# A change to a kernel

A Trainium2 kernel in raw Bass. Each change is traced through the code before it is run; then its result is given, and at the end why.

## The inputs

From the reference program:

~~~python
kernel_name = 'mk_xattn_ffn_d1_seqx_r4_f09b31'
~~~

The reference program's inputs, by name, type and shape:

~~~text
x: float32 [32, 128, 1024]
ctx_4096: float32 [32, 128, 1024]
L0_ffn_A: float32 [64, 16, 1024]
L0_ffn_B: float32 [64, 1024, 16]
L0_ffn_Wr: float32 [64, 1024]
~~~

## The kernel

This version passes the check below. Parts that the changes do not touch are left out, as marked.

~~~python
import concourse.bass as bass
from concourse import mybir
from contextlib import ExitStack
import numpy as np
L = 128
D = 1024
ROWS = 32
CH = 512
NT = CH // L
HALF = L // 2
TOPK = int(2 * np.log(L))
assert TOPK == 9
EXPERTS, RANK, CHOSEN = 64, 16, 16
KR_ALL = EXPERTS * RANK
SCALING = 32.0 / RANK
NC = D // L
AWC = KR_ALL + EXPERTS
GROUPS = ((0, 512), (512, 800), (800, AWC))
LN_EPS = 1e-5
TAKEN = -3.0e38
PLAIN = ("ident", "corr_inv")
SPLIT = ("even_fwd", "even_fwd_v", "odd_fwd", "odd_fwd_v", "even_inv", "odd_inv")
def constant_matrices():
# ... lines 24 to 42 stand in the diff
    odd_inv[HALF:] *= -1
    return dict(ident=np.eye(L), corr_inv=inv, even_fwd=even, even_fwd_v=even_v, odd_fwd=odd,
                odd_fwd_v=odd_v, even_inv=even_inv, odd_inv=odd_inv)
def high_part(a):
    f, e = np.frexp(a)
    return np.ldexp(np.rint(np.ldexp(f, 12)), e - 12)
def constant_arrays():
    m = constant_matrices()
    plain = np.concatenate([m[n] for n in PLAIN], 1).astype(np.float32)
    parts = []
# ... lines 53 to 59 stand in the diff
    fp32r = mybir.dt.float32r
    ALU = mybir.AluOpType
    ACT = mybir.ActivationFunctionType
    stack = ExitStack()
    with stack:
        def sb(name, shape, dt=fp32):
            return stack.enter_context(nc.sbuf_tensor(name, shape, dt))
        def sem(name):
            return stack.enter_context(nc.semaphore(name))
        aw = [sb(f"aw_{p}", [L, NC, AWC], fp32r) for p in ("hi", "lo")]
        bt = [sb(f"bt_{p}", [L, NC, D], fp32r) for p in ("hi", "lo")]
        plain = sb("plain", [L, len(PLAIN), L])
        split = sb("split", [L, 2 * len(SPLIT), L], fp32r)
        sign = sb("sign", [L, 1])
        ident = plain[:, 0, :]
        corr_inv = plain[:, 1, :]
# ... lines 76 to 82 stand in the diff
        qf = sb("qf", [L, CH])
        qs = sb("qs", [L, CH])
        ke_r = sb("ke_r", [L, 2, CH])
        ke_i = sb("ke_i", [L, 2, CH])
        ko_r = sb("ko_r", [L, CH])
        ko_i = sb("ko_i", [L, CH])
# ... lines 89 to 101 stand in the diff
        neg_max = sb("neg_max", [L, NT])
        next8 = sb("next8", [L, NT, 8])
        ninth = sb("ninth", [L, NT, 8])
        w_sum = sb("w_sum", [L, NT])
        w_inv = sb("w_inv", [L, NT])
        stats = sb("stats", [L, 2, 2, 6])
        mv = sb("mv", [L, 2, 2])
        rstd = sb("rstd", [L, 2])
        shift = sb("shift", [L, 2])
        minus_half = sb("minus_half", [L, 1])
        g8a = sb("g8a", [L, 8])
        g8b = sb("g8b", [L, 8])
        g_neg = sb("g_neg", [L, 1])
        g_rest = sb("g_rest", [L, EXPERTS])
        g_mark = sb("g_mark", [L, EXPERTS])
        g_exp = sb("g_exp", [L, EXPERTS])
        gate = sb("gate", [L, EXPERTS])
        g_sum = sb("g_sum", [L, 1])
        g_inv = sb("g_inv", [L, 1])
        out_scale = sb("out_scale", [L, 1])
        bank = [stack.enter_context(nc.psum_tensor(f"bank{b}", [L, 512], fp32)) for b in range(8)]
# ... lines 123 to 133 stand in the diff
        jobs += [(wr_t.rearrange("(c p) e -> p c e", p=L), aw[0][:, :, KR_ALL:], aw[1][:, :, KR_ALL:])]
        for src, dst in ((a_t, aw), (b_t, bt)):
            jobs += [(src[c * L:(c + 1) * L, n:n + CH], dst[0][:, c, n:n + CH], dst[1][:, c, n:n + CH])
                     for c in range(NC) for n in (0, CH)]
        PER_SLOT = -(-(len(jobs) - CONSTANTS) // 4)
        def staged(n):
            v = stage[n % 4]
            return v.rearrange("p (c e) -> p c e", e=EXPERTS) if n == CONSTANTS else v
        def jobs_of(i, s):
            first = CONSTANTS + (2 * i + s) * PER_SLOT
# ... lines 144 to 167 stand in the diff
            sem(n) for n in ("wt_mm", "q_mm", "ke_mm", "t_mm", "we_mm", "wo_mm", "corr_mm", "ko_mm", "out_mm",
                             "h_mm", "y_mm"))
        def after(eng, s, n):
            if not (isinstance(n, int) and n <= 0):
                eng.wait_ge(s, n)
        def alone(eng, s, n):
            if isinstance(n, int):
                eng.wait_ge(s, n)
                return
            with eng.register() as count:
                eng.reg_mov(count, n)
                n = eng.snap(count, min_val=1)
                eng.wait_ge(const_in, 32)
                eng.wait_ge(s, n)
        def iterations(eng, body):
            def peeled(i):
                body(i // 2, i % 2, i < ROWS, 1 <= i <= ROWS, i >= 2, i + 1 < ROWS)
            for i in (0, 1):
                peeled(i)
            with eng.Fori(1, ROWS // 2 - 1) as m:
                body(m, 0, True, True, True, True)
                body(m, 1, True, True, True, True)
            for i in range(ROWS - 2, ROWS + 2):
                peeled(i)
        block = stack.enter_context(nc.Block())
        @block.sync
        def _(sp):
            sp.dma_start(plain[:, :, :], plain_c.rearrange("p (n l) -> p n l", l=L)).then_inc(const_in, 16)
            sp.dma_start(sign[:, :], sign_c).then_inc(const_in, 16)
            def stage_in(n):
                if n >= 4:
# ... lines 199 to 210 stand in the diff
            load_c(0, 1)
# ... lines 212 to 262 stand in the diff
                nc.tensor.matmul(dst, st[0], mv_[0], start=start, stop=False)
                nc.tensor.matmul(dst, st[0], mv_[1], start=False, stop=False)
                return nc.tensor.matmul(dst, st[1], mv_[0], start=False, stop=stop)
            def pair(t):
                return t[0][:, :], t[1][:, :]
            def transposes():
                for h in range(2):
                    for c in range(NC // 2):
                        last = nc.tensor.transpose(P_T[h][:, c * L:(c + 1) * L],
                                                   act_in[:, (4 * h + c) * L:(4 * h + c + 1) * L], ident)
                    last.then_inc(t_mm, 1)
            def h_group(g, j):
                lo, hi = GROUPS[g]
                for c in range(NC):
                    if g == 2 and c % 4 == 0:
                        pe.wait_ge(t_hi, 4 * j + c // 4 + 1)
                        pe.wait_ge(t_lo, 4 * j + c // 4 + 1)
                    last = three(P_H[g][:, 0:hi - lo], (t_op[0][:, c, :], t_op[1][:, c, :]),
                                 (aw[0][:, c, lo:hi], aw[1][:, c, lo:hi]), c == 0, c == NC - 1)
                last.then_inc(h_mm, 1)
            def y_half(h, j):
                for c in range(NC):
                    if h == 0 and c % 4 == 0:
                        pe.wait_ge(t_hi, 4 * j + c // 4 + 3)
                        pe.wait_ge(t_lo, 4 * j + c // 4 + 3)
                    last = three(P_Y[h][:, :], (t_op[0][:, c, :], t_op[1][:, c, :]),
                                 (bt[0][:, c, h * 512:(h + 1) * 512], bt[1][:, c, h * 512:(h + 1) * 512]),
                                 c == 0, c == NC - 1)
# ... lines 291 to 345 stand in the diff
                        last.then_inc(corr_mm, 1)
                        if not ffn:
# ... lines 348 to 364 stand in the diff
            def copy(dst, src):
                return nc.scalar.activation(dst, src, ACT.Copy)
            def norm(dst, src, n):
                return nc.scalar.activation(dst, src, ACT.Identity, bias=shift[:, n:n + 1], scale=rstd[:, n:n + 1])
            def split_c_hi(u, s, i):
# ... lines 370 to 388 stand in the diff
                for s in range(2):
# ... lines 390 to 395 stand in the diff
                            if h == 0:
                                if s == 0:
                                    after(act, y_mm, 2 * j)
                                else:
# ... lines 400 to 465 stand in the diff
                pool.wait_ge(c_hi, u + 1)
                tt(c_op[1][:, :], c32[:, s, :], c_op[0][:, :].bitcast(fp32), ALU.subtract).then_inc(c_lo, 1)
            def split_q_lo(u):
                pool.wait_ge(q_hi, u + 1)
                tt(q_op[1][:, :], qf[:, :], q_op[0][:, :].bitcast(fp32), ALU.subtract).then_inc(q_lo, 1)
            def scale_and_shift(n, row, ready, rooted, done):
                alone(pool, ready, row + 1)
                nc.gpsimd.tensor_scalar(rstd[:, n:n + 1], mv[:, n, 1:2], LN_EPS, 1.0, ALU.add, ALU.mult)\
                    .then_inc(rooted, 1)
                pool.wait_ge(rooted, 2 * row + 1)
                tt(rstd[:, n:n + 1], rstd[:, n:n + 1], minus_half[:, :], ALU.pow).then_inc(rooted, 1)
                alone(pool, rooted, 2 * row + 2)
                nc.gpsimd.tensor_scalar(shift[:, n:n + 1], mv[:, n, 0:1], -1.0, rstd[:, n:n + 1],
                                        ALU.mult, ALU.mult).then_inc(done, 1)
            scale_and_shift(0, 0, mv1, rstd1, ln1)
            split_c_lo(0, 0)
            split_q_lo(0)
            def body(m, k, att, back, ffn, more):
                i = 2 * m + k
                j = i - 2
                for s in range(2):
                    u = 2 * i + s
# ... lines 488 to 515 stand in the diff
                            .then_inc(w_ready, 1)
            iterations(pool, body)
        @block.vector
        def _(dve):
            tt = nc.vector.tensor_tensor
            stt = nc.vector.scalar_tensor_tensor
            def statistics(src, n, row, step, done):
                for h in range(2):
                    last = nc.vector.bn_stats(stats[:, n, h, :], src[:, h * 512:(h + 1) * 512])
                last.then_inc(step, 1)
                alone(dve, step, row + 1)
                nc.vector.bn_aggr(mv[:, n, :], stats[:, n, :, :]).then_inc(done, 1)
            def choose_delays(u, corr_):
                alone(dve, corr_mm, u + 1)
                for t in range(NT):
                    last = nc.vector.max(top8[:, t, :], corr_[:, t * L:(t + 1) * L])
                last.then_inc(top_step, 1)
                dve.wait_ge(top_step, 5 * u + 1)
                nc.vector.tensor_scalar(neg_max[:, :], top8[:, :, 0], -1.0, None, ALU.mult)
                for t in range(NT):
                    last = nc.vector.match_replace(rest[:, t, :], top8[:, t, :], corr_[:, t * L:(t + 1) * L], TAKEN)
                last.then_inc(marked8, 1)
                alone(dve, marked8, u + 1)
                for t in range(NT):
                    last = nc.vector.max(next8[:, t, :], rest[:, t, :])
                last.then_inc(top_step, 1)
# ... lines 542 to 544 left out
                for t in range(NT):
                    last = nc.vector.match_replace(rest[:, t, :], ninth[:, t, :], rest[:, t, :], TAKEN)
                last.then_inc(top_step, 1)
                dve.wait_ge(top_step, 5 * u + 4)
                dve.wait_ge(w_exp, u + 1)
                for t in range(NT):
                    last = stt(w[:, t, :], rest[:, t, :], TAKEN, w[:, t, :], ALU.is_equal, ALU.mult,
                               accum_out=w_sum[:, t:t + 1])
                last.then_inc(top_step, 1)
                dve.wait_ge(top_step, 5 * u + 5)
                nc.vector.reciprocal(w_inv[:, :], w_sum[:, :]).then_inc(w_summed, 1)
            def gate_h(g, j):
                lo, hi = GROUPS[g][0] // RANK, min(GROUPS[g][1], KR_ALL) // RANK
                dve.wait_ge(h_mm, 3 * j + 3 - g)
                tt(act_in[:, lo * RANK:hi * RANK].rearrange("p (e r) -> p e r", r=RANK),
                   P_H[g][:, 0:(hi - lo) * RANK].rearrange("p (e r) -> p e r", r=RANK),
                   gate[:, lo:hi].unsqueeze(2).broadcast_to([L, hi - lo, RANK]), ALU.mult).then_inc(gated, 1)
            def gates(j):
# ... lines 563 to 565 left out
                nc.vector.max(g8a[:, :], score).then_inc(gate_step, 1)
                dve.wait_ge(gate_step, 6 * j + 1)
                nc.vector.tensor_scalar(g_neg[:, :], g8a[:, 0:1], -1.0, None, ALU.mult)
                nc.vector.match_replace(g_rest[:, :], g8a[:, :], score, TAKEN).then_inc(gates_marked, 1)
                alone(dve, gates_marked, j + 1)
                nc.vector.max(g8b[:, :], g_rest[:, :]).then_inc(gate_step, 1)
                alone(dve, gate_step, 6 * j + 2)
                nc.vector.match_replace(g_mark[:, :], g8b[:, :], g_rest[:, :], TAKEN).then_inc(gate_step, 1)
                dve.wait_ge(gate_step, 6 * j + 3)
                dve.wait_ge(gate_exp, j + 1)
                stt(gate[:, :], g_mark[:, :], TAKEN, g_exp[:, :], ALU.is_equal, ALU.mult, accum_out=g_sum[:, :])\
                    .then_inc(gate_step, 1)
                dve.wait_ge(gate_step, 6 * j + 4)
# ... lines 579 to 599 stand in the diff
                            half = slice(4 * h, 4 * h + 4)
# ... lines 601 to 663 stand in the diff
    import concourse.bacc as _bacc
    from concourse import mybir as _mybir
    from concourse.bass_utils import run_bass_kernel_spmd as _run
    a = _np.asarray(L0_ffn_A)
    b = _np.asarray(L0_ffn_B)
    plain_c, split_c, sign_c = constant_arrays()
    arrays = {
        "x": _np.ascontiguousarray(x),
        "ctx": _np.ascontiguousarray(ctx_4096),
        "a_t": _np.ascontiguousarray(a.reshape(KR_ALL, D).T),
        "wr_t": _np.ascontiguousarray(_np.asarray(L0_ffn_Wr).T),
        "b_t": _np.ascontiguousarray(b.transpose(0, 2, 1).reshape(KR_ALL, D)),
        "plain_c": plain_c, "split_c": split_c, "sign_c": sign_c,
# ... lines 677 to 680 left out
    args.append(nc.dram_tensor("out", (ROWS, L, D), _mybir.dt.float32, kind="ExternalOutput").ap())
# ... lines 682 to 684 left out
~~~

## The check

Each version is built for the chip and then run in the instruction-level simulator with its race detector on. The run must end, and the outputs must be finite and agree with the reference within bounds. A version can fail by a data race, a semaphore race, a deadlock, NaN or inf, wrong values, a read of memory that it has not written, or a refusal by the build. The simulator fills memory that was never written with NaN and refuses most reads of bytes that still belong to an earlier tile.

## Change 1, to the kernel above

~~~diff
--- before.py
+++ after.py
@@ -24,19 +24,19 @@
     t = np.arange(L)
     k = np.arange(1, HALF)
     even = np.zeros((L, L))
-    even[:, 0] = 1.0
+    even[:, 0] = np.where(t % 2 == 0, 2.0, 0.0)
     even[:, 1:HALF] = np.cos(2 * np.pi * np.outer(t, k) / L)
-    even[:, HALF] = np.where(t % 2 == 0, 1.0, -1.0)
+    even[:, HALF] = np.where(t % 2 == 0, 0.0, 2.0)
     even[:, HALF + 1:] = -np.sin(2 * np.pi * np.outer(t, k) / L)
     even_v = even.copy()
-    even_v[L - 1, 0] += L
+    even_v[L - 1, [0, HALF]] += L
     theta = np.pi * (2 * np.arange(HALF) + 1) / L
     odd = np.concatenate([np.cos(np.outer(t, theta)), -np.sin(np.outer(t, theta))], 1)
     odd_v = odd.copy()
     odd_v[L - 1] -= odd.sum(0)
     inv = even.T * (2.0 / L)
-    inv[0] /= 2
-    inv[HALF] /= 2
+    inv[0] /= 8
+    inv[HALF] /= 8
     even_inv = inv / 2
     even_inv[HALF + 1:] *= -1
     odd_inv = odd.T / L
@@ -53,7 +53,7 @@
     for n in SPLIT:
         hi = high_part(m[n])
         parts += [hi, high_part(m[n] - hi)]
-    sign = np.where(np.arange(L) < HALF, 1.0, -1.0).astype(np.float32)[:, None]
+    sign = np.where(np.arange(L) <= HALF, 1.0, -1.0).astype(np.float32)[:, None]
     return plain, np.concatenate(parts, 1).astype(np.float32), sign
 def build(nc: bass.Bass, x, ctx, a_t, wr_t, b_t, plain_c, split_c, sign_c, out):
     fp32 = mybir.dt.float32
@@ -76,7 +76,7 @@
         def const(name):
             n = 2 * SPLIT.index(name)
             return split[:, n, :], split[:, n + 1, :]
-        xa = sb("xa", [L, 2, D])
+        xa = sb("xa", [L, D])
         c32 = sb("c32", [L, 2, CH])
         c_op = [sb(f"c_{p}", [L, CH], fp32r) for p in ("hi", "lo")]
         q_op = [sb(f"q_{p}", [L, CH], fp32r) for p in ("hi", "lo")]
@@ -89,13 +89,14 @@
         rest = sb("rest", [L, NT, L])
         w = sb("w", [L, NT, L])
         wt_op = [sb(f"wt_{p}", [L, CH], fp32r) for p in ("hi", "lo")]
-        ze_op = wt_op
+        ze_op = [sb(f"ze_{p}", [L, CH], fp32r) for p in ("hi", "lo")]
         zo_op = [sb(f"zo_{p}", [L, CH], fp32r) for p in ("hi", "lo")]
         we = sb("we", [L, CH])
         we_s = sb("we_s", [L, CH])
         wo = sb("wo", [L, CH])
         wo_s = sb("wo_s", [L, CH])
         res = sb("res", [L, 2, D])
+        y = sb("y", [L, D])
         act_in = sb("act_in", [L, D])
         t_op = [sb(f"t_{p}", [L, NC, L], fp32r) for p in ("hi", "lo")]
         top8 = sb("top8", [L, NT, 8])
@@ -123,11 +124,12 @@
         P_H = bank[0:3]
         P_Y = bank[0:2]
         P_T = bank[3:5]
-        P_KO = bank[3]
+        P_KO, P_WO = bank[3], bank[4]
         P_WT = P_WE = bank[5]
-        P_Q = P_WO = P_OUT = bank[6]
+        P_Q = bank[6]
+        P_OUT = (bank[0], bank[2])
         P_KE = P_CORR = bank[7]
-        stage = [act_in[:, 0:CH], act_in[:, CH:], res[:, 1, 0:CH], res[:, 1, CH:]]
+        stage = [y[:, 0:CH], y[:, CH:], res[:, 1, 0:CH], res[:, 1, CH:]]
         split_flat = split[:, :, :].rearrange("p n l -> p (n l)")
         jobs = [(split_c[:, n:n + CH], split_flat[:, n:n + CH], None) for n in range(0, 2 * len(SPLIT) * L, CH)]
         CONSTANTS = len(jobs)
@@ -144,24 +146,23 @@
             return range(first, min(first + PER_SLOT, len(jobs)))
         const_in = sem("const_in")
         staged_in = [sem(f"staged_in{n}") for n in range(4)]
-        x_in = [sem(f"x_in{p}") for p in range(2)]
+        x_in = sem("x_in")
+        res_in = [sem(f"res_in{p}") for p in range(2)]
         c_in = [sem(f"c_in{p}") for p in range(2)]
-        q_swapped, ke_doubled, ko_doubled = sem("q_swapped"), sem("ke_doubled"), sem("ko_doubled")
-        we_swapped, wo_swapped = sem("we_swapped"), sem("wo_swapped")
-        stored = [sem(f"stored{p}") for p in range(2)]
+        stored = sem("stored")
         zeroed = sem("zeroed")
         q_lo, c_lo, q_terms, e_terms, o_terms = (sem(n) for n in ("q_lo", "c_lo", "q_terms", "e_terms", "o_terms"))
-        ze_lo, zo_lo, w_ready, half_kept = (sem(n) for n in ("ze_lo", "zo_lo", "w_ready", "half_kept"))
+        ze, zo, ze_lo, zo_lo, w_ready = (sem(n) for n in ("ze", "zo", "ze_lo", "zo_lo", "w_ready"))
         ln1, ln2, rstd1, rstd2 = (sem(n) for n in ("ln1", "ln2", "rstd1", "rstd2"))
         hi_staged = sem("hi_staged")
-        q_hi, q_full, c_hi, wt_hi, q_out, ke_out, ko_out = (
-            sem(n) for n in ("q_hi", "q_full", "c_hi", "wt_hi", "q_out", "ke_out", "ko_out"))
-        t_hi, we_out, wo_out, ze_hi, zo_hi, w_exp, ln_out, gate_exp = (
-            sem(n) for n in ("t_hi", "we_out", "wo_out", "ze_hi", "zo_hi", "w_exp", "ln_out", "gate_exp"))
+        q_hi, c_hi, wt_hi, q_swapped, ke_r_out, ke_i_out, ko_out = (
+            sem(n) for n in ("q_hi", "c_hi", "wt_hi", "q_swapped", "ke_r_out", "ke_i_out", "ko_out"))
+        t_hi, we_swapped, wo_swapped, ze_hi, zo_hi, w_exp, ln_out, gate_exp = (
+            sem(n) for n in ("t_hi", "we_swapped", "wo_swapped", "ze_hi", "zo_hi", "w_exp", "ln_out", "gate_exp"))
         lo_staged = sem("lo_staged")
-        mv1, mv2, wt_lo, t_lo, zc, ze, zo, marked8, w_summed, x2 = (
-            sem(n) for n in ("mv1", "mv2", "wt_lo", "t_lo", "zc", "ze", "zo", "marked8", "w_summed", "x2"))
-        real_term, real_terms = sem("real_term"), sem("real_terms")
+        mv1, mv2, wt_lo, t_lo, zc, marked8, w_summed, x2 = (
+            sem(n) for n in ("mv1", "mv2", "wt_lo", "t_lo", "zc", "marked8", "w_summed", "x2"))
+        q_real, e_real, o_real = sem("q_real"), sem("e_real"), sem("o_real")
         gates_marked, gated, result = (sem(n) for n in ("gates_marked", "gated", "result"))
         ln1_step, ln2_step, top_step, gate_step = (sem(n) for n in ("ln1_step", "ln2_step", "top_step", "gate_step"))
         wt_mm, q_mm, ke_mm, t_mm, we_mm, wo_mm, corr_mm, ko_mm, out_mm, h_mm, y_mm = (
@@ -199,12 +200,12 @@
                     sp.wait_ge(hi_staged, n - 3)
                     after(sp, lo_staged, n - 3 - CONSTANTS)
                 sp.dma_start(staged(n), jobs[n][0]).then_inc(staged_in[n % 4], 16)
-            def load_x(row, k):
-                sp.dma_start(xa[:, k, :], x[bass.ds(row, 1), :, :].rearrange("a p d -> (a p) d")).then_inc(x_in[k], 16)
+            def row_of(t, row):
+                return t[bass.ds(row, 1), :, :].rearrange("a p d -> (a p) d")
             def load_c(row, s):
                 sp.dma_start(c32[:, s, :], ctx[bass.ds(row, 1), :, s * CH:(s + 1) * CH]
                              .rearrange("a p d -> (a p) d")).then_inc(c_in[s], 16)
-            load_x(0, 0)
+            sp.dma_start(xa[:, :], row_of(x, 0)).then_inc(x_in, 16)
             load_c(0, 0)
             for n in range(CONSTANTS):
                 stage_in(n)
@@ -212,51 +213,31 @@
             def body(m, k, att, back, ffn, more):
                 i = 2 * m + k
                 if isinstance(m, int):
-                    next_row, done_row = i + 1, i - 2
+                    next_row, last_row, done_row = i + 1, i - 1, i - 2
                 else:
-                    next_row, done_row = sp.snap(i + 1), sp.snap(i - 2)
+                    next_row, last_row, done_row = sp.snap(i + 1), sp.snap(i - 1), sp.snap(i - 2)
                 for s in range(2):
                     u = 2 * i + s
-                    v = u - 1
-                    if s == 1 and more:
-                        after(sp, x2, 2 * i)
-                        after(sp, half_kept, i)
-                        load_x(next_row, 1 - k)
-                    if att:
-                        sp.wait_ge(q_out, u + 1)
-                        after(sp, zc, u)
-                        sp.dma_start(qs[1:HALF, :], qf[HALF + 1:L, :]).then_inc(q_swapped, 16)
-                        sp.dma_start(qs[HALF + 1:L, :], qf[1:HALF, :]).then_inc(q_swapped, 16)
-                        sp.wait_ge(ke_out, u + 1)
-                        sp.dma_start(ke_r[HALF + 1:L, s, :], ke_r[1:HALF, s, :]).then_inc(ke_doubled, 16)
-                        sp.dma_start(ke_i[1:HALF, s, :], ke_i[HALF + 1:L, s, :]).then_inc(ke_doubled, 16)
-                    if (back if s == 0 else att):
-                        after(sp, ze, v)
-                        sp.wait_ge(we_out, v + 1)
-                        sp.dma_start(we_s[1:HALF, :], we[HALF + 1:L, :]).then_inc(we_swapped, 16)
-                        sp.dma_start(we_s[HALF + 1:L, :], we[1:HALF, :]).then_inc(we_swapped, 16)
-                        sp.wait_ge(wo_out, v + 1)
-                        after(sp, zo, v)
-                        sp.dma_start(wo_s[0:HALF, :], wo[HALF:L, :]).then_inc(wo_swapped, 16)
-                        sp.dma_start(wo_s[HALF:L, :], wo[0:HALF, :]).then_inc(wo_swapped, 16)
-                    if att and more:
-                        sp.wait_ge(c_hi, u + 1)
+                    if s == 0 and back:
+                        after(sp, result, 2 * i - 4)
+                        sp.dma_start(res[:, 1 - k, :], row_of(x, last_row)).then_inc(res_in[1 - k], 16)
+                    if more:
                         sp.wait_ge(c_lo, u + 1)
                         load_c(next_row, s)
-                    if att:
-                        sp.wait_ge(ko_out, u + 1)
-                        sp.dma_start(ko_r[HALF:L, :], ko_r[0:HALF, :]).then_inc(ko_doubled, 16)
-                        sp.dma_start(ko_i[0:HALF, :], ko_i[HALF:L, :]).then_inc(ko_doubled, 16)
+                    if s == 0 and more:
+                        sp.wait_ge(q_hi, 2 * i + 2)
+                        sp.dma_start(xa[:, :], row_of(x, next_row)).then_inc(x_in, 16)
                     if isinstance(m, int) and i < 2:
                         for n in jobs_of(i, s):
                             stage_in(n)
                     if s == 1 and ffn:
                         sp.wait_ge(result, 2 * (i - 1))
-                        sp.dma_start(out[bass.ds(done_row, 1), :, :].rearrange("a p d -> (a p) d"),
-                                     res[:, k, :]).then_inc(stored[k], 16)
+                        sp.dma_start(row_of(out, done_row), y[:, :]).then_inc(stored, 16)
+                if isinstance(m, int) and i == 1:
+                    sp.wait_ge(hi_staged, len(jobs))
+                    sp.wait_ge(lo_staged, len(jobs) - CONSTANTS)
             iterations(sp, body)
-            for k in range(2):
-                sp.wait_ge(stored[k], 16 * (ROWS // 2))
+            sp.wait_ge(stored, 16 * ROWS)
         @block.tensor
         def _(pe):
             def three(dst, st, mv_, start, stop):
@@ -291,55 +272,75 @@
                 last.then_inc(y_mm, 1)
             pe.wait_ge(const_in, 32)
             pe.wait_ge(hi_staged, CONSTANTS)
+            def start_unit(u):
+                pe.wait_ge(c_hi, u + 1)
+                pe.wait_ge(c_lo, u + 1)
+                after(pe, marked8, u)
+                after(pe, w_exp, u)
+                three(P_KE[:, :], const("even_fwd_v"), pair(c_op), True, True).then_inc(ke_mm, 1)
+                pe.wait_ge(q_hi, u + 1)
+                pe.wait_ge(q_lo, u + 1)
+                after(pe, q_real, u)
+                after(pe, q_swapped, u)
+                three(P_Q[:, :], const("even_fwd"), pair(q_op), True, True).then_inc(q_mm, 1)
+            start_unit(0)
             def body(m, k, att, back, ffn, more):
                 i = 2 * m + k
                 j = i - 2
-                if isinstance(m, int) and i == 2:
-                    pe.wait_ge(hi_staged, len(jobs))
-                    pe.wait_ge(lo_staged, len(jobs) - CONSTANTS)
                 for s in range(2):
                     u = 2 * i + s
                     v = u - 1
+                    z = u - 2
                     prev = back if s == 0 else att
+                    if prev:
+                        pe.wait_ge(w_ready, v + 1)
+                        after(pe, e_real, v)
+                        after(pe, we_swapped, v)
+                        for t in range(NT):
+                            last = nc.tensor.transpose(P_WT[:, t * L:(t + 1) * L], w[:, t, :], ident)
+                        last.then_inc(wt_mm, 1)
                     if ffn:
                         if s == 0:
                             pe.wait_ge(ln_out, j + 1)
                         else:
                             pe.wait_ge(gated, 3 * (j + 1))
                         after(pe, ko_out, u if att else 2 * ROWS)
+                        after(pe, o_real, v if prev else 2 * ROWS)
+                        after(pe, wo_swapped, v if prev else 2 * ROWS)
                         transposes()
-                    if prev:
-                        pe.wait_ge(w_ready, v + 1)
-                        after(pe, we_out, v)
-                        for t in range(NT):
-                            last = nc.tensor.transpose(P_WT[:, t * L:(t + 1) * L], w[:, t, :], ident)
-                        last.then_inc(wt_mm, 1)
-                    if att:
-                        pe.wait_ge(q_hi, u + 1)
-                        pe.wait_ge(q_lo, u + 1)
-                        after(pe, x2, v)
-                        three(P_Q[:, :], const("even_fwd"), pair(q_op), True, True).then_inc(q_mm, 1)
-                        pe.wait_ge(c_hi, u + 1)
-                        pe.wait_ge(c_lo, u + 1)
-                        three(P_KE[:, :], const("even_fwd_v"), pair(c_op), True, True).then_inc(ke_mm, 1)
+                    if back:
+                        pe.wait_ge(ze_hi, z + 1)
+                        pe.wait_ge(ze_lo, z + 1)
+                        pe.wait_ge(zo_hi, z + 1)
+                        pe.wait_ge(zo_lo, z + 1)
+                        if s == 0:
+                            after(pe, result, 2 * j)
+                        if s == 1 and not ffn:
+                            after(pe, x2, z - 1)
+                        three(P_OUT[s][:, :], const("even_inv"), pair(ze_op), True, False)
+                        three(P_OUT[s][:, :], const("odd_inv"), pair(zo_op), False, True).then_inc(out_mm, 1)
                     if prev:
                         pe.wait_ge(wt_hi, v + 1)
                         pe.wait_ge(wt_lo, v + 1)
                         three(P_WE[:, :], const("even_fwd"), pair(wt_op), True, True).then_inc(we_mm, 1)
-                        if att:
-                            pe.wait_ge(q_out, u + 1)
+                        if ffn:
+                            pe.wait_ge(t_hi, 4 * j + 2 * s + 2)
+                            pe.wait_ge(t_lo, 4 * j + 2 * s + 2)
                         else:
-                            pe.wait_ge(x2, v)
+                            after(pe, o_real, v)
+                            after(pe, wo_swapped, v)
                         three(P_WO[:, :], const("odd_fwd"), pair(wt_op), True, True).then_inc(wo_mm, 1)
                     if ffn and s == 0:
                         after(pe, result, 2 * j)
+                        pe.wait_ge(x2, 2 * i - 2 if back else 2 * ROWS)
                         h_group(2, j)
                         h_group(1, j)
                     if ffn and s == 1:
                         y_half(0, j)
                     if att:
                         pe.wait_ge(zc, u + 1)
-                        pe.wait_ge(ke_out, u + 1)
+                        pe.wait_ge(ke_r_out, u + 1)
+                        pe.wait_ge(ke_i_out, u + 1)
                         for t in range(NT):
                             last = nc.tensor.matmul(P_CORR[:, t * L:(t + 1) * L], qf[:, t * L:(t + 1) * L], corr_inv,
                                                     start=True, stop=True)
@@ -348,17 +349,15 @@
                             after(pe, ko_out, u)
                         three(P_KO[:, :], const("odd_fwd_v"), pair(c_op), True, True).then_inc(ko_mm, 1)
                     if ffn and s == 0:
+                        pe.wait_ge(x2, 2 * i - 1 if back else 2 * ROWS)
                         h_group(0, j)
                     if ffn and s == 1:
                         y_half(1, j)
-                    if prev:
-                        pe.wait_ge(ze_hi, v + 1)
-                        pe.wait_ge(ze_lo, v + 1)
-                        pe.wait_ge(zo_hi, v + 1)
-                        pe.wait_ge(zo_lo, v + 1)
-                        pe.wait_ge(wo_out, v + 1)
-                        three(P_OUT[:, :], const("even_inv"), pair(ze_op), True, False)
-                        three(P_OUT[:, :], const("odd_inv"), pair(zo_op), False, True).then_inc(out_mm, 1)
+                    if att and (s == 0 or more):
+                        start_unit(u + 1)
+                if isinstance(m, int) and i == 1:
+                    pe.wait_ge(hi_staged, len(jobs))
+                    pe.wait_ge(lo_staged, len(jobs) - CONSTANTS)
             iterations(pe, body)
         @block.scalar
         def _(act):
@@ -370,19 +369,22 @@
                 act.wait_ge(c_in[s], 16 * (i + 1))
                 after(act, ko_mm, u)
                 copy(c_op[0][:, :], c32[:, s, :]).then_inc(c_hi, 1)
-            def split_q_hi(u, s, i, k):
+            def split_q_hi(u, s, i):
                 act.wait_ge(ln1, i + 1)
                 after(act, corr_mm, u)
-                xs = xa[:, k, s * CH:(s + 1) * CH]
-                norm(qf[:, :], xs, 0).then_inc(q_full, 1)
+                xs = xa[:, s * CH:(s + 1) * CH]
+                norm(qf[:, :], xs, 0)
                 norm(q_op[0][:, :], xs, 0).then_inc(q_hi, 1)
+            def swapped(dst, src):
+                copy(dst[0:HALF, :], src[HALF:L, :])
+                return copy(dst[HALF:L, :], src[0:HALF, :])
             def stage_hi(n):
                 act.wait_ge(staged_in[n % 4], 16 * (n // 4 + 1))
                 copy(jobs[n][1], staged(n)).then_inc(hi_staged, 1)
             for n in range(CONSTANTS):
                 stage_hi(n)
             split_c_hi(0, 0, 0)
-            split_q_hi(0, 0, 0, 0)
+            split_q_hi(0, 0, 0)
             def body(m, k, att, back, ffn, more):
                 i = 2 * m + k
                 j = i - 2
@@ -390,6 +392,15 @@
                     u = 2 * i + s
                     v = u - 1
                     prev = back if s == 0 else att
+                    if att:
+                        act.wait_ge(ke_mm, u + 1)
+                        after(act, e_real, u - 1)
+                        copy(ke_r[0:HALF, s, :], P_KE[0:HALF, :])
+                        copy(ke_r[HALF:L, s, :], P_KE[0:HALF, :]).then_inc(ke_r_out, 1)
+                    if prev:
+                        act.wait_ge(wt_mm, v + 1)
+                        after(act, wo_mm, v)
+                        copy(wt_op[0][:, :], P_WT[:, :]).then_inc(wt_hi, 1)
                     if ffn:
                         for h in range(2):
                             act.wait_ge(t_mm, 4 * j + 2 * s + h + 1)
@@ -400,66 +411,61 @@
                                     act.wait_ge(h_mm, 3 * (j + 1))
                             copy(t_op[0][:, 4 * h:4 * h + 4, :].rearrange("p c l -> p (c l)"), P_T[h][:, :])\
                                 .then_inc(t_hi, 1)
-                    if prev:
-                        act.wait_ge(wt_mm, v + 1)
-                        after(act, out_mm, v)
-                        copy(wt_op[0][:, :], P_WT[:, :]).then_inc(wt_hi, 1)
                     if att:
                         act.wait_ge(q_mm, u + 1)
-                        copy(qf[:, :], P_Q[:, :]).then_inc(q_out, 1)
-                        act.wait_ge(ke_mm, u + 1)
-                        after(act, ze, u - 1)
-                        copy(ke_r[:, s, :], P_KE[:, :])
-                        copy(ke_i[HALF:L, s, :], P_KE[HALF:L, :]).then_inc(ke_out, 1)
+                        after(act, zc, u)
+                        swapped(qs, P_Q).then_inc(q_swapped, 1)
+                        after(act, e_terms, u - 1)
+                        copy(ke_i[0:HALF, s, :], P_KE[HALF:L, :])
+                        nc.scalar.activation(ke_i[HALF:L, s, :], P_KE[HALF:L, :], ACT.Copy, scale=sign[HALF:L, :])\
+                            .then_inc(ke_i_out, 1)
                     if prev:
                         act.wait_ge(we_mm, v + 1)
-                        after(act, ze_lo, v)
-                        copy(we[:, :], P_WE[:, :]).then_inc(we_out, 1)
+                        after(act, ze, v)
+                        swapped(we_s, P_WE).then_inc(we_swapped, 1)
                         act.wait_ge(wo_mm, v + 1)
-                        after(act, zo_lo, v)
-                        copy(wo[:, :], P_WO[:, :]).then_inc(wo_out, 1)
-                    if s == 0 and back:
-                        act.wait_ge(x2, 2 * i - 1)
-                        after(act, stored[1 - k], 16 * (m + k - 1))
-                        copy(res[:, 1 - k, 0:CH], xa[:, 1 - k, 0:CH]).then_inc(half_kept, 1)
+                        after(act, zo, v)
+                        swapped(wo_s, P_WO).then_inc(wo_swapped, 1)
                     if ffn and s == 0:
                         act.wait_ge(gates_marked, j + 1)
                         nc.scalar.activation(g_exp[:, :], P_H[2][:, GROUPS[2][1] - GROUPS[2][0] - EXPERTS:
                                                                  GROUPS[2][1] - GROUPS[2][0]],
                                              ACT.Exp, bias=g_neg[:, :]).then_inc(gate_exp, 1)
+                    if s == 1 and back:
+                        act.wait_ge(ln2, i)
+                        after(act, t_mm, 4 * (j + 1))
+                        norm(act_in[:, :], res[:, 1 - k, :], 1).then_inc(ln_out, 1)
                     if prev:
                         act.wait_ge(ze, v + 1)
+                        after(act, out_mm, v)
                         copy(ze_op[0][:, :], we[:, :]).then_inc(ze_hi, 1)
                         act.wait_ge(zo, v + 1)
                         copy(zo_op[0][:, :], wo[:, :]).then_inc(zo_hi, 1)
+                    if att and (s == 0 or more):
+                        split_q_hi(u + 1, 1 - s, i + s)
                     if att:
                         act.wait_ge(marked8, u + 1)
                         for t in range(NT):
                             last = nc.scalar.activation(w[:, t, :], P_CORR[:, t * L:(t + 1) * L], ACT.Exp,
                                                         bias=neg_max[:, t:t + 1])
                         last.then_inc(w_exp, 1)
-                        act.wait_ge(ko_mm, u + 1)
-                        after(act, zo, u)
-                        copy(ko_r[:, :], P_KO[:, :])
-                        copy(ko_i[HALF:L, :], P_KO[HALF:L, :]).then_inc(ko_out, 1)
                     if att and (s == 0 or more):
                         split_c_hi(u + 1, 1 - s, i + s)
-                        split_q_hi(u + 1, 1 - s, i + s, k if s == 0 else 1 - k)
+                    if att:
+                        act.wait_ge(ko_mm, u + 1)
+                        after(act, o_real, u)
+                        after(act, o_terms, u)
+                        copy(ko_r[0:HALF, :], P_KO[0:HALF, :])
+                        copy(ko_r[HALF:L, :], P_KO[0:HALF, :])
+                        copy(ko_i[0:HALF, :], P_KO[HALF:L, :])
+                        nc.scalar.mul(ko_i[HALF:L, :], P_KO[HALF:L, :], -1.0).then_inc(ko_out, 1)
                     if isinstance(m, int) and i < 2:
                         for n in jobs_of(i, s):
                             stage_hi(n)
-                    if s == 1 and back:
-                        if isinstance(m, int) and i == 1:
-                            act.wait_ge(lo_staged, len(jobs) - CONSTANTS)
-                        act.wait_ge(ln2, i)
-                        after(act, t_mm, 4 * (j + 1))
-                        norm(act_in[:, :], res[:, 1 - k, :], 1).then_inc(ln_out, 1)
             iterations(act, body)
         @block.gpsimd
         def _(pool):
             tt = nc.gpsimd.tensor_tensor
-            for t in (qs[:, :], we_s[:, :], ke_i[:, :, :]):
-                nc.gpsimd.memset(t, 0.0)
             nc.gpsimd.memset(minus_half[:, :], -0.5)
             nc.gpsimd.memset(ninth[:, :, :], TAKEN).then_inc(zeroed, 1)
             def split_c_lo(u, s):
@@ -488,28 +494,35 @@
                     v = u - 1
                     prev = back if s == 0 else att
                     if att:
-                        pool.wait_ge(q_swapped, 32 * (u + 1))
-                        pool.wait_ge(ke_doubled, 32 * (u + 1))
+                        pool.wait_ge(q_swapped, u + 1)
+                        pool.wait_ge(ke_i_out, u + 1)
                         tt(qs[:, :], qs[:, :], ke_i[:, s, :], ALU.mult).then_inc(q_terms, 1)
                     if prev:
-                        pool.wait_ge(we_swapped, 32 * (v + 1))
+                        pool.wait_ge(we_swapped, v + 1)
                         tt(we_s[:, :], we_s[:, :], ke_i[:, 1 - s, :], ALU.mult).then_inc(e_terms, 1)
-                        pool.wait_ge(wo_swapped, 32 * (v + 1))
-                        pool.wait_ge(ko_doubled, 32 * (v + 1))
+                        pool.wait_ge(wo_swapped, v + 1)
+                        pool.wait_ge(ko_out, v + 1)
                         tt(wo_s[:, :], wo_s[:, :], ko_i[:, :], ALU.mult).then_inc(o_terms, 1)
+                    if s == 1 and back:
+                        after(pool, ln_out, i - 1)
+                        scale_and_shift(1, i - 1, mv2, rstd2, ln2)
+                    if prev:
+                        pool.wait_ge(e_real, v + 1)
+                        pool.wait_ge(e_terms, v + 1)
+                        tt(we[:, :], we[:, :], we_s[:, :], ALU.add).then_inc(ze, 1)
+                        pool.wait_ge(o_real, v + 1)
+                        pool.wait_ge(o_terms, v + 1)
+                        tt(wo[:, :], wo[:, :], wo_s[:, :], ALU.add).then_inc(zo, 1)
                         pool.wait_ge(ze_hi, v + 1)
                         tt(ze_op[1][:, :], we[:, :], ze_op[0][:, :].bitcast(fp32), ALU.subtract).then_inc(ze_lo, 1)
                         pool.wait_ge(zo_hi, v + 1)
                         tt(zo_op[1][:, :], wo[:, :], zo_op[0][:, :].bitcast(fp32), ALU.subtract).then_inc(zo_lo, 1)
-                    if s == 1 and back:
-                        after(pool, ln_out, i - 1)
-                        scale_and_shift(1, i - 1, mv2, rstd2, ln2)
                     if s == 1 and more:
                         pool.wait_ge(q_hi, 2 * i + 2)
                         scale_and_shift(0, i + 1, mv1, rstd1, ln1)
                     if att and (s == 0 or more):
+                        split_q_lo(u + 1)
                         split_c_lo(u + 1, 1 - s)
-                        split_q_lo(u + 1)
                     if att:
                         pool.wait_ge(w_summed, u + 1)
                         tt(w[:, :, :], w[:, :, :], w_inv[:, :, None].broadcast_to([L, NT, L]), ALU.mult)\
@@ -579,21 +592,32 @@
                 nc.vector.reciprocal(g_inv[:, :], g_sum[:, :]).then_inc(gate_step, 1)
                 dve.wait_ge(gate_step, 6 * j + 5)
                 nc.vector.tensor_scalar(out_scale[:, :], g_inv[:, :], SCALING, None, ALU.mult).then_inc(gate_step, 1)
+            def add_up(h, j, k):
+                dve.wait_ge(y_mm, 2 * j + h + 1)
+                if h == 0:
+                    dve.wait_ge(gate_step, 6 * j + 6)
+                    after(dve, stored, 16 * j)
+                half = slice(h * 512, (h + 1) * 512)
+                stt(y[:, half], P_Y[h][:, :], out_scale[:, :], res[:, k, half], ALU.mult, ALU.add).then_inc(result, 1)
             def stage_lo(n):
                 _, hi, lo = jobs[n]
                 dve.wait_ge(hi_staged, n + 1)
                 tt(lo, staged(n), hi.bitcast(fp32), ALU.subtract).then_inc(lo_staged, 1)
             dve.wait_ge(const_in, 32)
             dve.wait_ge(zeroed, 1)
-            dve.wait_ge(x_in[0], 16)
-            statistics(xa[:, 0, :], 0, 0, ln1_step, mv1)
+            dve.wait_ge(x_in, 16)
+            statistics(xa, 0, 0, ln1_step, mv1)
             def body(m, k, att, back, ffn, more):
                 i = 2 * m + k
                 j = i - 2
                 for s in range(2):
                     u = 2 * i + s
                     v = u - 1
+                    z = u - 2
                     prev = back if s == 0 else att
+                    if prev:
+                        dve.wait_ge(wt_hi, v + 1)
+                        tt(wt_op[1][:, :], P_WT[:, :], wt_op[0][:, :].bitcast(fp32), ALU.subtract).then_inc(wt_lo, 1)
                     if ffn:
                         for h in range(2):
                             dve.wait_ge(t_hi, 4 * j + 2 * s + h + 1)
@@ -601,63 +625,50 @@
                             tt(t_op[1][:, half, :].rearrange("p c l -> p (c l)"), P_T[h][:, :],
                                t_op[0][:, half, :].rearrange("p c l -> p (c l)").bitcast(fp32), ALU.subtract)\
                                 .then_inc(t_lo, 1)
-                    if prev:
-                        dve.wait_ge(wt_hi, v + 1)
-                        tt(wt_op[1][:, :], P_WT[:, :], wt_op[0][:, :].bitcast(fp32), ALU.subtract).then_inc(wt_lo, 1)
+                    if att:
+                        dve.wait_ge(ke_r_out, u + 1)
+                        dve.wait_ge(q_swapped, u + 1)
+                        tt(qf[:, :], P_Q[:, :], ke_r[:, s, :], ALU.mult).then_inc(q_real, 1)
+                    if prev:
+                        after(dve, ze_lo, v)
+                        dve.wait_ge(we_swapped, v + 1)
+                        tt(we[:, :], P_WE[:, :], ke_r[:, 1 - s, :], ALU.mult).then_inc(e_real, 1)
+                        after(dve, zo_lo, v)
+                        dve.wait_ge(wo_swapped, v + 1)
+                        dve.wait_ge(ko_out, v + 1)
+                        tt(wo[:, :], P_WO[:, :], ko_r[:, :], ALU.mult).then_inc(o_real, 1)
+                    if back:
+                        dve.wait_ge(out_mm, z + 1)
+                        dve.wait_ge(res_in[1 - k], 16 * (m + k))
+                        half = res[:, 1 - k, s * CH:(s + 1) * CH]
+                        tt(half, half, P_OUT[s][:, :], ALU.add).then_inc(x2, 1)
+                    if att:
+                        dve.wait_ge(q_real, u + 1)
+                        dve.wait_ge(q_terms, u + 1)
+                        tt(qf[:, :], qf[:, :], qs[:, :], ALU.add).then_inc(zc, 1)
                     if s == 1 and back:
                         dve.wait_ge(x2, 2 * i)
-                        dve.wait_ge(half_kept, i)
                         after(dve, ln2, i - 1)
                         statistics(res[:, 1 - k, :], 1, i - 1, ln2_step, mv2)
-                    if att:
-                        dve.wait_ge(q_swapped, 32 * (u + 1))
-                        dve.wait_ge(ke_doubled, 32 * (u + 1))
-                        tt(qf[:, :], qf[:, :], ke_r[:, s, :], ALU.mult).then_inc(real_term, 1)
-                        dve.wait_ge(real_term, u + 1)
-                        dve.wait_ge(q_terms, u + 1)
-                        stt(qf[:, :], qs[:, :], sign[:, :], qf[:, :], ALU.mult, ALU.add).then_inc(zc, 1)
-                    if prev:
-                        dve.wait_ge(we_swapped, 32 * (v + 1))
-                        tt(we[:, :], we[:, :], ke_r[:, 1 - s, :], ALU.mult)
-                        dve.wait_ge(wo_swapped, 32 * (v + 1))
-                        dve.wait_ge(ko_doubled, 32 * (v + 1))
-                        tt(wo[:, :], wo[:, :], ko_r[:, :], ALU.mult).then_inc(real_terms, 1)
                     if ffn and s == 0:
                         gates(j)
                         gate_h(2, j)
                     if s == 1 and more:
-                        dve.wait_ge(x_in[1 - k], 16 * (m + k + 1))
+                        dve.wait_ge(x_in, 16 * (i + 2))
                         dve.wait_ge(ln1, i + 1)
-                        statistics(xa[:, 1 - k, :], 0, i + 1, ln1_step, mv1)
-                    if prev:
-                        dve.wait_ge(real_terms, v + 1)
-                        dve.wait_ge(e_terms, v + 1)
-                        stt(we[:, :], we_s[:, :], sign[:, :], we[:, :], ALU.mult, ALU.add).then_inc(ze, 1)
-                        dve.wait_ge(o_terms, v + 1)
-                        stt(wo[:, :], wo_s[:, :], sign[:, :], wo[:, :], ALU.mult, ALU.add).then_inc(zo, 1)
+                        statistics(xa, 0, i + 1, ln1_step, mv1)
+                    if ffn and s == 1:
+                        add_up(0, j, k)
                     if att:
                         choose_delays(u, P_CORR)
                     if ffn and s == 0:
                         gate_h(1, j)
                         gate_h(0, j)
                     if ffn and s == 1:
-                        for h in range(2):
-                            dve.wait_ge(y_mm, 2 * j + h + 1)
-                            if h == 0:
-                                dve.wait_ge(gate_step, 6 * j + 6)
-                            half = res[:, k, h * 512:(h + 1) * 512]
-                            stt(half, P_Y[h][:, :], out_scale[:, :], half, ALU.mult, ALU.add).then_inc(result, 1)
+                        add_up(1, j, k)
                     if isinstance(m, int) and i < 2:
                         for n in jobs_of(i, s):
                             stage_lo(n)
-                    if prev:
-                        dve.wait_ge(out_mm, v + 1)
-                        if s == 1:
-                            half = xa[:, k, 0:CH]
-                            tt(half, half, P_OUT[:, :], ALU.add).then_inc(x2, 1)
-                        else:
-                            after(dve, stored[1 - k], 16 * (m + k - 1))
-                            tt(res[:, 1 - k, CH:], xa[:, 1 - k, CH:], P_OUT[:, :], ALU.add).then_inc(x2, 1)
             iterations(dve, body)
 def kernel(x, ctx_4096, L0_ffn_A, L0_ffn_B, L0_ffn_Wr):
     import numpy as _np
~~~

### Trace

Step 1. The diff in order.
- Constants: DC and Nyquist columns of `even` become even-t and odd-t sums of weight 2; `even_v` adds L to both; `inv` rows 0 and HALF are divided by 8; `sign` is +1 up to HALF.
- Buffers: `xa` loses its second slot, `ze_op` gets its own memory, `y` is new.
- PSUM: `P_WO` is bank 4, `P_OUT` is banks 0 and 2; staging moves from `act_in` to `y`.
- Semaphores: swap and double DMAs go; `x_in` and `stored` become single; `res_in`, `q_real`, `e_real`, `o_real` come in.
- SP: only loads, staging and stores remain.
- PE: `start_unit` runs ahead; OUT runs two units late.
- ACT: swaps are PSUM copies. Pool adds ze/zo. DVE multiplies from PSUM; `add_up` writes `y`.

Step 2. Is the packed arithmetic right? Let q have DC a and Nyquist b, and k have c and d. Row 0 is a+b, row HALF is a-b. Row 0 product: (a+b)(c+d)+(a-b)(c-d)=2(ac+bd). Row HALF needs a plus: `scale=sign[HALF:L, :]` gives +1 at HALF, so 2(ac-bd). Inverse weight is 2·(2/128)/8 = 1/(2·128), giving (ac+bd)/128 at even t and (ac-bd)/128 at odd t, the same as (ac+(-1)^t bd)/128. Adding L to DC alone adds it to both c+d and c-d, which `[0, HALF]` does. Rows above HALF still get -1. The odd path negates with `nc.scalar.mul(..., -1.0)` on HALF and above, as the old sign did. The values agree.

Step 3. Space. Large tensors in bytes per partition: aw 69632, bt 65536, plain and split 7168, xa/c32/c_op/q_op 16384, qf/qs 4096, ke 8192, ko 4096, rest/w 4096, wt/ze/zo 12288, we group 8192, res 8192, y 4096, act_in 4096, t_op 8192: 224256. Small ones are 1672 as declared. The total is 225928 against 229376 (224 KiB), so about 3.4 KB remain before any DMA scratch is taken off. The 208 KiB figure cannot be the limit here, since the passing version already holds about 221.8 KB.

Step 4. Were the removed memsets needed? `qs` and `we_s` are written in both halves by `swapped`; `ke_i` gets 0:HALF and HALF:L; `ko_i` both. Every byte has a writer before Pool's `q_swapped`, `ke_i_out`, `we_swapped` and `ko_out` waits. `sign` is read by ACT after `q_mm`, and PE waited `const_in` 32 before any matmul. No unwritten read arises.

Step 5. Operand rules. DVE products take one PSUM input each. Pool's new adds are SBUF only. ACT takes a pointer scale per the Trainium skill's ScalarE page; sign and P_KE both start at partition 64. ACT outputs at another start partition (64 to 0) are quadrant-aligned; the skill states no rule against this.

Step 6. Bank 7. `start_unit(u+1)` writes P_KE over P_CORR after `marked8` and `w_exp` reach u+1, covering both readers. Correlation waits `ke_r_out` and `ke_i_out`. Bank 6: P_Q is rewritten after `q_real` and `q_swapped`. ACT and DVE on P_Q are kept apart by DVE's `wait_ge(q_swapped, u + 1)`, and on P_WE and P_WO by their swap waits, so the PSUM collision the skill describes does not occur.

Step 7. Banks 3, 4, 5. Transposes into 3 and 4 wait `ko_out` u, `o_real` v, `wo_swapped` v. WO then waits `t_hi`/`t_lo` 4j+2s+2, both halves read. KO into bank 3 follows on PE. WT into 5 waits `e_real` and `we_swapped` v; WE waits `wt_hi`, `wt_lo`. These orders hold.

Step 8. Banks 0 and 2, the densest sharing. OUT[0] at i waits `result` 2j, the end of row j-1's P_Y reads. At i=2 that wait vanishes; is i=1's x2 read of bank 0 ordered? Before it PE waited `ln_out` 1, which follows ln2, mv2 and `x2` 2. Closed. OUT[1] follows `gated` 3(j+1), after gate_h(2) and `gate_exp`. At i=2, h_group(2) waits x2≥2 and h_group(0) x2≥3; at i=33 both wait 64, all units done.

Step 9. SBUF lifetimes. ke_r slot s: `e_real` u-1 means unit u-2 has been used; ke_i has `e_terms` u-1. ko waits `o_real`, `o_terms` u. `ze_op[0]` and `zo_op[0]` follow `out_mm` v, the use of unit v-1. `we` waits `ze_lo`, `we_s` waits `ze`. `qf` is rewritten by norm after `corr_mm`; DVE's product into it follows q_lo through q_mm and q_swapped. In-place same-engine reads are guarded: zc by `q_real`, ze by `e_terms`, statistics by `x2` 2i.

Step 10. Row buffers. xa row i+1 is loaded after `q_hi` 2i+2; mv1 statistics precede that. res[1-k] at i is loaded after `result` 2i-4, row i-3's add_up at i-1. Counts: i=1 waits res_in[0] 16, i=2 res_in[1] 16, i=3 res_in[0] 32. y: add_up waits `stored` 16j with only j stores issued, so no later DMA can fill the count. Staging in y and res[:, 1] ends with SP's waits after i=1, before res[:, 1] loads at i=2; y is first written by DVE later.

Step 11. Deadlock, first trip. PE start_unit(0) → ACT ke_r, qs, ke_i → DVE q_real, Pool q_terms, DVE zc → corr 1 → ACT split_q_hi(1), DVE marked8, ACT w_exp, KO, c_hi 2, Pool q_lo, c_lo → start_unit(1). SP then has q_hi 2, loads xa row 1 and stages. At (0,1), stats need x_in 32, issued by SP at (0,0); ln1 2 follows Pool's ze_lo/zo_lo, whose ze_hi/zo_hi come before ACT's split_q_hi. No cycle.

Step 12. Middle trip, i=2. s=0: ACT wt_hi, t_hi, swaps; DVE wt_lo, t_lo, q_real, e_real, o_real, x2, zc, gates. H2 precedes corr on PE, and zc precedes gates on DVE, so neither blocks. ze_hi waits out_mm v, issued in the same slot before WE. s=1: ACT waits ln2, from Pool before ze and DVE statistics after zc; of ACT both need only work it has done by then. add_up(0) needs y_half(0), ahead of corr; add_up(1) needs y_half(1), after KO.

Step 13. Last trips. i=32 s=0 has v=63, OUT z=62; s=1 has OUT z=63 with ze_lo 64. i=33 waits ln_out 32 and x2 64; SP stores row 31 and waits `stored` 512. The counts are reachable.

Step 14. Weighing. No fault was found. The riskiest new access is OUT into banks 0 and 2 shared with P_H and P_Y; `pe.wait_ge(x2, 2 * i - 2 if back else 2 * ROWS)` and its partner for group 0, with the `result` and `gated` waits, close it. Left-over risk is an unseen builder check on the ACT partition move or space. A pass is forecast.

Verdict before the run: it passes the check (chance of passing: 86 in 100).

### Result

The version passed the check.

## Why change 1 passed

A near version failed with a data race:

~~~text
RaceCondition: Single-core race (core 0)
WRITE(res) without proper synchronization with prior op WRITE(res) that updates staged_in2 to 144, but this WRITE only waited on staged_in2 >= 128. Both are SDMA packets (numbered per (queue, engine) ring, over the whole run, in the order their producers registered them): prior is packets on HWDGE queue of SP (qSPDynamicHW) engines 0,1,2,3,4,5,6,7,8,9,10,11,12,13,14,15 (#46 on engine 0); current is packets on HWDGE queue of SP (qSPDynamicHW) engines 0,1,2,3,4,5,6,7,8,9,10,11,12,13,14,15 (#48 on engine 0): same ring (engine 0), but no packet from #46 up to (not including) #48 carries DMB or WB, [cut]
[cut]
~~~

From that version to this one:

~~~diff
--- before.py
+++ after.py
@@ -234,4 +234,7 @@
                         sp.wait_ge(result, 2 * (i - 1))
                         sp.dma_start(row_of(out, done_row), y[:, :]).then_inc(stored, 16)
+                if isinstance(m, int) and i == 1:
+                    sp.wait_ge(hi_staged, len(jobs))
+                    sp.wait_ge(lo_staged, len(jobs) - CONSTANTS)
             iterations(sp, body)
             sp.wait_ge(stored, 16 * ROWS)
@@ -285,7 +288,4 @@
                 i = 2 * m + k
                 j = i - 2
-                if isinstance(m, int) and i == 2:
-                    pe.wait_ge(hi_staged, len(jobs))
-                    pe.wait_ge(lo_staged, len(jobs) - CONSTANTS)
                 for s in range(2):
                     u = 2 * i + s
@@ -356,4 +356,7 @@
                     if att and (s == 0 or more):
                         start_unit(u + 1)
+                if isinstance(m, int) and i == 1:
+                    pe.wait_ge(hi_staged, len(jobs))
+                    pe.wait_ge(lo_staged, len(jobs) - CONSTANTS)
             iterations(pe, body)
         @block.scalar
~~~

The weak point is `res`, which is both a staging area and a DMA target. `stage` puts slot 2 in `res[:, 1, 0:CH]`. At i=2, k=0, SP loads `res[:, 1 - k, :]`, slot 1, straight over it.

There are 36 jobs: 3 constants, 1 for `wr_t`, 32 for the weights. Slot 2 takes n=2, 6, ..., 34, nine loads, so `staged_in2` ends at 144. To issue n=34, SP waits `hi_staged` for 31, which proves only n=30, that is 128. Those are the message's two numbers. Counting SP's DMAs from 0, job 34 is #46, job 35 is #48 minus one, and the i=2 load of `res` is #48, so that pair is likely the one reported.

`sp.wait_ge(hi_staged, len(jobs))` and `sp.wait_ge(lo_staged, len(jobs) - CONSTANTS)` at i=1 close it: ACT and DVE have consumed every staged block before the load goes out. The Trainium skill's DMA page gives the rule: two DMAs on one queue are not ordered; only a completion wait orders them.

The kernel before the change staged there too, but ACT and DVE wrote `res`, each after its own staging work, and ACT also after its `lo_staged` wait at i=1.

On a chip. No chip run of this version is shown, and a pass in the simulator leaves that open.

The trace in hindsight. The forecast was right. Step 10 decided it: it names SP's waits after i=1 as the end of staging in `res[:, 1]`, before the i=2 load. It gave this one clause and no counts; step 14 ranked banks 0 and 2 as riskier.

One slip, in step 8: "At i=2 that wait vanishes". i=2 runs inside `Fori`, where `j` is not a Python int, so `after` does emit the wait, with value 0. It orders nothing, and the step's own argument through `ln_out` 1 and `x2` 2 still holds.

The space sum recounts to 224256 + 1672 = 225928 bytes. The result settles, for build and simulator, the doubts over space and ACT's move from partition 64 to 0.

To carry over. When a buffer that was used for staging becomes the target of a later DMA, check that the issuing queue waits until the last staged block has landed and been read; sharing the queue does not order the two writes.
